# A change to a kernel

A Trainium2 kernel in Tile for eight cores. Each change is traced through the code before it is run; then its result is given, and at the end why.

## The inputs

From the reference program:

~~~python
kernel_name = 'mk_vit_tower_d1_tok_img1024_r4_df9e49'
~~~

The reference program's inputs, by name, type and shape, before any split over the cores:

~~~text
x: bfloat16 [64, 3, 224, 224]
L0_tok_W: bfloat16 [256, 768]
L0_tok_b: bfloat16 [256]
L0_attn_log_A: bfloat16 [256]
L0_attn_W_B: bfloat16 [256, 256]
L0_attn_b_B: bfloat16 [256]
L0_attn_W_C: bfloat16 [256, 256]
L0_attn_b_C: bfloat16 [256]
L0_attn_W_D: bfloat16 [256, 256]
L0_attn_b_D: bfloat16 [256]
L0_attn_log_dt: bfloat16 [1]
L0_ffn_in_proj_w: bfloat16 [768, 256]
L0_ffn_in_proj_b: bfloat16 [768]
L0_ffn_out_proj_w: bfloat16 [256, 256]
L0_ffn_out_proj_b: bfloat16 [256]
L0_ffn_ln1_g: bfloat16 [256]
L0_ffn_ln1_b: bfloat16 [256]
L0_ffn_ln2_g: bfloat16 [256]
L0_ffn_ln2_b: bfloat16 [256]
L0_ffn_wg: bfloat16 [256, 8]
L0_ffn_w1: bfloat16 [8, 256, 1024]
L0_ffn_b1: bfloat16 [8, 1024]
L0_ffn_w2: bfloat16 [8, 1024, 256]
L0_ffn_b2: bfloat16 [8, 256]
~~~

## The kernel

This version passes the check below.

~~~python
import numpy as np
import concourse.bass as bass
import concourse.tile as tile
from concourse import mybir
from concourse.kernels.custom_comms.mesh import (
    tile_mesh_allgather_device,
    tile_mesh_alltoall_device,
)
F32, F16, BF = mybir.dt.float32, mybir.dt.float16, mybir.dt.bfloat16
AF, ALU, AX = mybir.ActivationFunctionType, mybir.AluOpType, mybir.AxisListType
G8 = [list(range(8))]
CAP, NT, NC, NP, NQ = 1568, 196, 26, 13, 208
EPS = 1e-5
GROUPS = [(0, 2), (2, 5), (5, 9), (9, 13)]
def input_shard_spec():
    ax = ("core_a", "core_b", "hbm")
    return {
        "x": (ax, None, None, None),
        "L0_ffn_w1": (ax, None, None),
        "L0_ffn_b1": (ax, None),
        "L0_ffn_w2": (ax, None, None),
        "L0_ffn_b2": (ax, None),
    }
def _consts():
    k = np.arange(128)[:, None]
    m = np.arange(128)[None, :]
    ident = k == m
    row = (k % 64) == (m % 64)
    first = row & (k < 64) & (m >= 64)
    tri = (k < 64) & (k < m % 64)
    dup = (k < 64) & (k == m % 64)
    blk = (k // 64) == (m // 64)
    e01 = (k < 2) & (m >= 0)
    f16 = np.concatenate([ident, row, first, tri, dup, blk, e01, e01, e01, e01], 1).astype(np.float16)
    tab = np.zeros((8, 32), np.float32)
    for c in range(8):
        tab[c, 0:13] = [1.0 if 26 * c + 2 * t < NT else 0.0 for t in range(13)]
        tab[c, 16:24] = [1.0 if cc < c else 0.0 for cc in range(8)]
    return f16, tab
def kernel(tc, ins, outs):
    nc = tc.nc
    V, S, P, T, Q = nc.vector, nc.scalar, nc.gpsimd, nc.tensor, nc.sync
    ins = {k: v[:] for k, v in ins.items()}
    out = outs[0][:]
    big_np, tab_np = _consts()
    big_d = nc.inline_tensor(big_np, name="cst_big")
    tab_d = nc.inline_tensor(tab_np, name="cst_tab")
    hsnd = nc.dram_tensor("hsnd", [8, 8, NC, 256], BF)
    hrcv = nc.dram_tensor("hrcv", [8, 8, NC, 256], BF)
    gdr = nc.dram_tensor("gdr", [4, 32, 128], F16)
    pid = nc.sync.partition_id()
    with tc.sbuf_pool(name="const", bufs=1) as cp:
        A = tc.tile_pool(name="pa", bufs=1)
        ap_ = A.__enter__()
        big = cp.tile([128, 1280], F16, name="big")
        S.dma_start(out=big[:, 0:128], in_=big_d[:, 0:128])
        x = ins["x"]
        xt = []
        for t in range(3):
            n = 3 if t < 2 else 2
            X = ap_.tile([126, 3584], BF, name=f"X{t}")
            xsrc = x[3 * t:3 * t + n].rearrange("i c (gh pr) w -> (i c gh) (pr w)", pr=16)
            for h in range(2):
                Q.dma_start(out=X[0:n * 42, h * 1792:(h + 1) * 1792], in_=xsrc[:, h * 1792:(h + 1) * 1792])
            xt.append(X)
            if t == 0:
                Wsb = ap_.tile([128, 2, 768], BF, name="Wsb")
                S.dma_start(out=Wsb[:], in_=ins["L0_tok_W"].rearrange("(h p) k -> p h k", p=128))
                S.dma_start(out=big[:, 128:1280], in_=big_d[:, 128:1280])
        ident = big[:, 0:128]
        mrow = big[:, 128:256]
        mfirst = big[:, 256:384]
        mtri = big[:, 384:512]
        mdup = big[:, 512:640]
        mblk = big[:, 640:768]
        e01 = big[:, 768:1280]
        def load_rows(name, key, rows, pool=cp):
            t = pool.tile([128, rows // 128, ins[key].shape[-1]], BF, name=name)
            Q.dma_start(out=t[:], in_=ins[key].rearrange("(h p) k -> p h k", p=128))
            return t
        br = cp.tile([128, 3, 256], BF, name="br")
        P.memset(br[:], 0.0)
        def brow(slot, r, key):
            S.dma_start(out=br[r:r + 1, slot, :], in_=ins[key].unsqueeze(0))
        def col(name, key, n, eng):
            t = cp.tile([128, n // 128], BF, name=name)
            src = ins[key]
            src = src if src.ndim == 1 else src[0]
            eng.dma_start(out=t[:], in_=src.rearrange("(h p) -> p h", p=128))
            return t
        def bcast(name, key, n):
            t = cp.tile([128, n], BF, name=name)
            S.dma_start(out=t[:], in_=ins[key].unsqueeze(0).partition_broadcast(128))
            return t
        brow(0, 0, "L0_tok_b")
        brow(1, 0, "L0_attn_b_B")
        brow(2, 0, "L0_attn_b_C")
        brow(2, 1, "L0_attn_b_D")
        ldt = bcast("ldt", "L0_attn_log_dt", 1)
        WB = load_rows("WB", "L0_attn_W_B", 256, ap_)
        WC = load_rows("WC", "L0_attn_W_C", 256, ap_)
        WD = load_rows("WD", "L0_attn_W_D", 256, ap_)
        lAc = col("lAc", "L0_attn_log_A", 256, S)
        b2b = bcast("b2b", "L0_ffn_ln2_b", 256)
        w1 = ap_.tile([128, 2, 1024], BF, name="w1")
        Q.dma_start(out=w1[:], in_=ins["L0_ffn_w1"][0].rearrange("(h p) k -> p h k", p=128))
        w2 = ap_.tile([128, 8, 256], BF, name="w2")
        Q.dma_start(out=w2[:], in_=ins["L0_ffn_w2"][0].rearrange("(h p) k -> p h k", p=128))
        WI = load_rows("WI", "L0_ffn_in_proj_w", 768, ap_)
        WO = load_rows("WO", "L0_ffn_out_proj_w", 256, ap_)
        WG = load_rows("WG", "L0_ffn_wg", 256)
        g1b = bcast("g1b", "L0_ffn_ln1_g", 256)
        b1b = bcast("b1b", "L0_ffn_ln1_b", 256)
        g2b = bcast("g2b", "L0_ffn_ln2_g", 256)
        g1c = col("g1c", "L0_ffn_ln1_g", 256, Q)
        b1nc = col("b1nc", "L0_ffn_ln1_b", 256, Q)
        inb = col("inb", "L0_ffn_in_proj_b", 768, Q)
        eb1 = col("eb1", "L0_ffn_b1", 1024, Q)
        eb2 = col("eb2", "L0_ffn_b2", 256, Q)
        bO = col("bO", "L0_ffn_out_proj_b", 256, Q)
        tab = cp.tile([128, 32], F32, name="tab")
        Q.dma_start(out=tab[:], in_=tab_d[bass.ds(pid, 1), :].partition_broadcast(128))
        identb = cp.tile([128, 128], BF, name="identb")
        V.tensor_copy(out=identb[:], in_=ident)
        nidentb = cp.tile([128, 128], BF, name="nidentb")
        V.tensor_scalar(nidentb[:], ident, -1.0, None, op0=ALU.mult)
        mh = cp.tile([128, 4], F32, name="mh")
        V.memset(mh[:], -0.5)
        def ln_scalars(pool, mv, n, w, tag, std=None):
            r = pool.tile([128, 3, 4], F32, tag=tag, name=tag)
            V.tensor_scalar(r[:n, 2, 0:w], mv[:, :, 1], EPS, None, op0=ALU.add)
            P.tensor_tensor(out=r[:n, 0, 0:w], in0=r[:n, 2, 0:w], in1=mh[:n, 0:w], op=ALU.pow)
            V.scalar_tensor_tensor(r[:n, 1, 0:w], mv[:, :, 0], -1.0, r[:n, 0, 0:w], op0=ALU.mult, op1=ALU.mult)
            if std is not None:
                V.tensor_tensor(out=std, in0=r[:n, 2, 0:w], in1=r[:n, 0, 0:w], op=ALU.mult)
            return r
        Vb = cp.tile([128, NC, 2, 128], F16, name="Vb")
        P.memset(Vb[:], 0.0)
        oh = cp.tile([128, 16, 8], F16, name="oh")
        pref = cp.tile([128, 8], F32, name="pref")
        for e in range(8):
            P.memset(pref[:, e:e + 1], float(8 - e))
        gmp = []
        for g in range(4):
            gt = cp.tile([128, 16, 8], F16, name=f"gmp{g}")
            P.memset(gt[:], 0.0)
            gmp.append(gt)
        zr = cp.tile([128, 64, 2, NC], F16, name="zr")
        hh = cp.tile([128, NP, 256], BF, name="hh")
        W12 = cp.tile([128, 8, 514], F16, name="W12")
        WIT = cp.tile([128, 2, 768], BF, name="WIT")
        WOT = cp.tile([128, 2, 256], BF, name="WOT")
        wgs = cp.tile([128, 2, 8], F16, name="wgs")
        wgb = cp.tile([128, 8], F32, name="wgb")
        obr = cp.tile([128, 2], F32, name="obr")
        B12 = cp.tile([128, 4, 256], F16, name="B12")
        inb32 = cp.tile([128, 6], F32, name="inb32")
        g1c32 = cp.tile([128, 2], F32, name="g1c32")
        with tc.psum_pool(name="psa", bufs=3) as ps, tc.tile_pool(name="wk", bufs=3) as wp:
            def tp(dt=BF):
                return ps.tile([128, 1024], dt, tag="tp", name="tp")
            def mm():
                return ps.tile([128, 512], F32, tag="mm", name="mm", bufs=5)
            WT = ap_.tile([128, 3, 2, 256], BF, name="WT")
            XT = ap_.tile([128, 2, 4768], BF, name="XT")
            V.memset(XT[:, :, 4704:4768], 0.0)
            for q, js in ((0, (0, 1)), (1, (2,))):
                t = tp()
                for a, j in enumerate(js):
                    for h in range(2):
                        for e in range(2):
                            o = ((a * 2 + h) * 2 + e) * 128
                            T.transpose(t[:, o:o + 128], Wsb[:, e, j * 256 + h * 128:j * 256 + h * 128 + 128], identb[:])
                S.copy(out=WT[:, js[0]:js[-1] + 1].rearrange("p j h e -> p (j h e)"), in_=t[:, 0:len(js) * 512])
            def patches(t):
                n = 126 if t < 2 else 84
                XR = ap_.tile([126, 2, 14, 128], BF, name=f"XR{t}")
                for h in range(2):
                    V.tensor_copy(out=XR[:n, h].rearrange("p g (r c) -> p g r c", r=8),
                                  in_=xt[t][:n, h * 1792:(h + 1) * 1792].rearrange("p (r g c) -> p g r c", r=8, g=14))
                for h in range(2):
                    for b in range(2):
                        pt = tp()
                        for w in range(7):
                            T.transpose(pt[:, w * n:(w + 1) * n], XR[:n, h, b * 7 + w, :], identb[:n, :n])
                        dst = XT[:, h, t * 1764:t * 1764 + n * 14].rearrange("p (a g) -> p a g", g=14)[:, :, b * 7:b * 7 + 7]
                        S.copy(out=dst, in_=pt[:, 0:7 * n].rearrange("p (g a) -> p a g", g=7))
            def transposed(dst, src, ro, scale=None):
                for k in range(2):
                    pt = tp()
                    for r in range(ro):
                        T.transpose(pt[:, r * 128:(r + 1) * 128], src[:, r, k * 128:(k + 1) * 128], identb[:])
                    if scale is not None:
                        V.tensor_scalar(dst[:, k, :], pt[:, :ro * 128], scale, None, op0=ALU.mult)
                    else:
                        S.copy(out=dst[:, k, :], in_=pt[:, :ro * 128])
            WBT = ap_.tile([128, 2, 256], BF, name="WBT")
            WDT = ap_.tile([128, 2, 256], BF, name="WDT")
            WCT = ap_.tile([128, 2, 256], F16, name="WCT")
            coef = ap_.tile([128, 2, 2 * NQ], F32, name="coef")
            dt = cp.tile([128, 1], F32, name="dt")
            Ab = cp.tile([128, 2], F32, name="Ab")
            def ssm_weights():
                S.activation(out=dt[:], in_=ldt[:], func=AF.Exp)
                S.activation(out=Ab[:], in_=lAc[:], func=AF.Exp)
                V.tensor_scalar(Ab[:], Ab[:], dt[:], None, op0=ALU.mult)
                S.activation(out=Ab[:], in_=Ab[:], func=AF.Exp, scale=-1.0)
                P.memset(coef[:], 0.0)
                for h in range(2):
                    for i in range(2):
                        c = coef[:, h, i * NQ + 1:(i + 1) * NQ]
                        V.tensor_scalar(c, c, Ab[:, h:h + 1], None, op0=ALU.add)
                transposed(WBT, WB, 2)
                transposed(WDT, WD, 2)
                transposed(WCT, WC, 2, dt[:])
            u = ap_.tile([104, 8, 2, 256], F16, name="u")
            st1 = ap_.tile([104, 8, 2, 2], F32, name="st1")
            std1 = ap_.tile([104, 8, 2], F32, name="std1")
            dstd = ap_.tile([104, 8, 2, 104], F16, name="dstd")
            uT = ap_.tile([128, 2, 8, NQ], F16, name="uT")
            xs = ap_.tile([128, 2, 8, NQ], F16, name="xs")
            zsend = ap_.tile([128, 8, 8, 2, NC], F16, name="zsend")
            hs = ap_.tile([104, 8, 2, 256], BF, name="hs")
            def stats(dst_mv, src, n):
                b6 = wp.tile([128, 6], F32, tag="b6", name="b6", bufs=4)
                V.bn_stats(out=b6[:n, :], in_=src)
                V.bn_aggr(out=dst_mv, in_=b6[:n, :])
            def embed(img):
                m = mm()
                for hf in range(2):
                    o = m[:104, hf * 256:(hf + 1) * 256]
                    T.matmul(o, lhsT=e01[:, 0:104], rhs=br[:, 0, :], start=True, stop=False)
                    for k in range(6):
                        j, h = k % 3, k // 3
                        c0 = img * 588 + hf * 312 + j
                        T.matmul(o, lhsT=XT[:, h, c0:c0 + 310:3], rhs=WT[:, j, h, :], start=False, stop=(k == 5))
                for hf in range(2):
                    o = m[:104, hf * 256:(hf + 1) * 256]
                    stats(st1[:, img, hf, :], o, 104)
                r = ln_scalars(wp, st1[:, img], 104, 2, "ra", std1[:, img, :])
                for hf in range(2):
                    S.activation(out=u[:, img, hf, :], in_=m[:104, hf * 256:(hf + 1) * 256], func=AF.Identity, scale=r[:104, 0, hf:hf + 1], bias=r[:104, 1, hf:hf + 1])
                for hf in range(2):
                    P.tensor_scalar(dstd[:, img, hf, :], ident[:104, :104], std1[:, img, hf:hf + 1], None, op0=ALU.mult)
                t = tp(F16)
                for k in range(2):
                    for hf in range(2):
                        T.transpose(t[:, k * NQ + hf * 104:k * NQ + hf * 104 + 104], u[:, img, hf, k * 128:(k + 1) * 128], ident[:104, :104])
                V.tensor_copy(out=uT[:, :, img, :], in_=t[:, 0:2 * NQ].rearrange("p (k n) -> p k n", k=2))
            def scan(b):
                for h in range(2):
                    m = mm()
                    T.matmul(m[:, 0:2 * NQ], lhsT=br[:, 1, h * 128:(h + 1) * 128], rhs=e01[:, 0:2 * NQ], start=True, stop=False)
                    for k in range(2):
                        T.matmul(m[:, 0:2 * NQ], lhsT=WBT[:, k, h * 128:(h + 1) * 128], rhs=uT[:, k, 2 * b:2 * b + 2, :].rearrange("p a n -> p (a n)"), start=False, stop=(k == 1))
                    V.tensor_tensor_scan(out=xs[:, h, 2 * b:2 * b + 2, :].rearrange("p a n -> p (a n)"), data0=coef[:, h, :], data1=m[:, 0:2 * NQ], initial=0.0, op0=ALU.mult, op1=ALU.add)
            def ssm_out(img):
                m = mm()
                mv = wp.tile([104, 2, 2], F32, tag="mv", name="mv")
                for hf in range(2):
                    o = m[:104, hf * 256:(hf + 1) * 256]
                    n0 = hf * 104
                    T.matmul(o, lhsT=e01[:, 0:104], rhs=br[:, 2, :], start=True, stop=False)
                    T.matmul(o, lhsT=dstd[:, img, hf, :], rhs=u[:, img, hf, :], start=False, stop=False)
                    for k in range(2):
                        T.matmul(o, lhsT=uT[:, k, img, n0:n0 + 104], rhs=WDT[:, k, :], start=False, stop=False)
                    for k in range(2):
                        T.matmul(o, lhsT=xs[:, k, img, n0:n0 + 104], rhs=WCT[:, k, :], start=False, stop=(k == 1))
                for hf in range(2):
                    stats(mv[:, hf, :], m[:104, hf * 256:(hf + 1) * 256], 104)
                r = ln_scalars(wp, mv[:], 104, 2, "ra")
                zs = wp.tile([104, 2, 256], F16, tag="zs", name="zs")
                for hf in range(2):
                    S.activation(out=zs[:, hf, :], in_=m[:104, hf * 256:(hf + 1) * 256], func=AF.Identity, scale=r[:104, 0, hf:hf + 1], bias=r[:104, 1, hf:hf + 1])
                tt = tp(F16)
                for k in range(2):
                    for hf in range(2):
                        T.transpose(tt[:, k * NQ + hf * 104:k * NQ + hf * 104 + 104], zs[:, hf, k * 128:(k + 1) * 128], ident[:104, :104])
                V.tensor_copy(out=zsend[:, :, img].rearrange("p c k n -> p k c n"), in_=tt[:, 0:2 * NQ].rearrange("p (k c n) -> p k c n", k=2, c=8))
                for hf in range(2):
                    S.activation(out=hs[:, img, hf, :], in_=m[:104, hf * 256:(hf + 1) * 256], func=AF.Identity, bias=st1[:, img, hf, 0:1])
                    Q.dma_start(out=hsnd[4 * hf:4 * hf + 4, img], in_=hs[:, img, hf, :])
            def merged():
                V.tensor_copy(out=inb32[:], in_=inb[:])
                V.tensor_copy(out=g1c32[:], in_=g1c[:])
                w1T = ap_.tile([128, 8, 256], BF, name="w1T")
                for q in range(2):
                    t = tp()
                    for k in range(2):
                        for f in range(4):
                            T.transpose(t[:, f * 256 + k * 128:f * 256 + k * 128 + 128], w1[:, k, (q * 4 + f) * 128:(q * 4 + f + 1) * 128], identb[:])
                    S.copy(out=w1T[:, q * 4:q * 4 + 4, :].rearrange("p f d -> p (f d)"), in_=t[:])
                w12m = ap_.tile([128, 514], F16, name="w12m")
                for k in range(2):
                    m = mm()
                    for f in range(8):
                        T.matmul(m[:, 0:256], lhsT=w1T[:, f, k * 128:(k + 1) * 128], rhs=w2[:, f, :], start=(f == 0), stop=(f == 7))
                    V.tensor_scalar(w12m[:, k * 256:(k + 1) * 256], m[:, 0:256], g1c32[:, k:k + 1], None, op0=ALU.mult)
                hb = mm()
                for f in range(8):
                    for k in range(2):
                        T.matmul(hb[:, f:f + 1], lhsT=w1[:, k, f * 128:(f + 1) * 128], rhs=b1nc[:, k:k + 1], start=(k == 0), stop=(k == 1))
                hbT = ap_.tile([128, 8], BF, name="hbT")
                V.tensor_tensor(out=hbT[:], in0=hb[:, 0:8], in1=eb1[:], op=ALU.add)
                for d in range(2):
                    for f in range(8):
                        T.matmul(hb[:, 16 + d:17 + d], lhsT=w2[:, f, d * 128:(d + 1) * 128], rhs=hbT[:, f:f + 1], start=(f == 0), stop=(f == 7))
                V.tensor_tensor(out=w12m[:, 512:514], in0=hb[:, 16:18], in1=eb2[:], op=ALU.add)
                tile_mesh_allgather_device(tc, W12[:], w12m[:], "R p f -> S p R f", replica_groups=G8)
            def attention_weights():
                transposed(WIT, WI, 6)
                transposed(WOT, WO, 2)
                m = mm()
                for f in range(2):
                    for k in range(2):
                        T.matmul(m[:, f:f + 1], lhsT=WOT[:, k, f * 128:(f + 1) * 128], rhs=inb[:, 4 + k:5 + k], start=(k == 0), stop=(k == 1))
                V.tensor_tensor(out=obr[:], in0=m[:, 0:2], in1=bO[:], op=ALU.add)
                for k in range(2):
                    V.tensor_scalar(wgs[:, k, :], WG[:, k, :], g1c32[:, k:k + 1], None, op0=ALU.mult)
                m = mm()
                for k in range(2):
                    T.matmul(m[:, 0:8], lhsT=b1nc[:, k:k + 1].to_broadcast([128, 128]), rhs=WG[:, k, :], start=(k == 0), stop=(k == 1))
                V.tensor_copy(out=wgb[:], in_=m[:, 0:8])
            patches(0)
            for n in range(12):
                if n % 3 == 1 and n < 6:
                    patches(n // 3 + 1)
                if n < 8:
                    embed(n)
                if n == 0:
                    ssm_weights()
                if n % 2 == 0 and 2 <= n < 10:
                    scan(n // 2 - 1)
                if n >= 4:
                    ssm_out(n - 4)
                if n == 5:
                    merged()
                if n == 7:
                    attention_weights()
            tile_mesh_alltoall_device(tc, zr[:].rearrange("p (r l) k n -> p r (l k n)", r=8), zsend[:].rearrange("p c l k n -> p c (l k n)"), replica_groups=G8)
            b12t = ap_.tile([128, 2, 4, 128], F16, name="b12t")
            P.memset(b12t[:], 0.0)
            for d in range(2):
                for t in range(4):
                    P.tensor_copy(out=b12t[:, d, t, t * 8:t * 8 + 8], in_=W12[:, :, 512 + d])
            bt = tp(F16)
            for t in range(4):
                for d in range(2):
                    T.transpose(bt[:, t * 256 + d * 128:t * 256 + d * 128 + 128], b12t[:, d, t, :], ident)
            S.copy(out=B12[:].rearrange("p t d -> p (t d)"), in_=bt[:])
            hin, hout = hsnd[:].rearrange("s l n d -> s (l n d)"), hrcv[:].rearrange("s l n d -> s (l n d)")
            tile_mesh_alltoall_device(tc, hout, hin, "R S F -> S R F", replica_groups=G8)
            for n2 in range(2):
                Q.dma_start(out=hh[n2 * 64:n2 * 64 + 64], in_=hrcv[:].rearrange("r l (t two) d -> two (r l) t d", two=2)[n2])
        A.__exit__(None, None, None)
        with tc.tile_pool(name="pc", bufs=1) as cc, tc.tile_pool(name="wc", bufs=2) as wc, tc.psum_pool(name="psc", bufs=2) as ps:
            def tp16():
                return ps.tile([128, 1024], F16, tag="tp", name="tp16")
            def mm():
                return ps.tile([128, 512], F32, tag="mm", name="mm", bufs=4)
            zl = cc.tile([128, 2, NC, 64], F16, name="zl")
            QT = cc.tile([128, 2, NP * 128], F16, name="QT")
            KT = cc.tile([128, 2, NP * 128], F16, name="KT")
            z1T = cc.tile([128, NP, 2, 128], F16, name="z1T")
            y1 = cc.tile([128, NP, 256], F16, name="y1")
            moe = cc.tile([128, NP, 256], F16, name="moe")
            def inputs(g):
                a, b = GROUPS[g]
                np_ = b - a
                W = np_ * 128
                cols = slice(a * 128, b * 128)
                zv = zr[:].rearrange("p l k n -> p k n l")
                for dst, f0, eng in ((QT, 0, 0), (KT, 2, 1)):
                    for f in range(2):
                        m = mm()
                        for k in range(2):
                            T.matmul(m[:, 0:W], lhsT=WIT[:, k, (f0 + f) * 128:(f0 + f + 1) * 128], rhs=zv[:, k, 2 * a:2 * b], start=(k == 0), stop=(k == 1))
                        if eng == 0:
                            S.activation(out=dst[:, f, cols], in_=m[:, 0:W], func=AF.Identity, bias=inb32[:, f0 + f:f0 + f + 1])
                        else:
                            V.tensor_scalar(dst[:, f, cols], m[:, 0:W], inb32[:, f0 + f:f0 + f + 1], None, op0=ALU.add)
                for n0 in range(2 * a, 2 * b, 4):
                    nn = min(4, 2 * b - n0)
                    m = mm()
                    for n in range(nn):
                        for h2 in range(2):
                            for k in range(2):
                                T.matmul(m[h2 * 64:h2 * 64 + 64, n * 128:(n + 1) * 128], lhsT=zr[:, :, k, n0 + n],
                                         rhs=WIT[:, k, 512:768].rearrange("p (a h d) -> p h a d", a=2, h=2)[:, h2], start=(k == 0), stop=(k == 1))
                    for h2 in range(2):
                        pr = slice(h2 * 64, h2 * 64 + 64)
                        (S.copy if h2 else V.tensor_copy)(out=Vb[pr, n0:n0 + nn, :, h2 * 64:h2 * 64 + 64], in_=m[pr, 0:nn * 128].rearrange("p (n a d) -> p n a d", n=nn, a=2))
            def scores(g):
                a, b = GROUPS[g]
                np_ = b - a
                W = np_ * 128
                sc = ps.tile([128, 2, 512], F32, tag="sc", name="sc", bufs=1)
                for t in range(np_):
                    for n2 in range(2):
                        c0 = (a + t) * 128 + n2 * 64
                        for hp in range(2):
                            for h2 in range(2):
                                pr = slice(h2 * 64, h2 * 64 + 64)
                                T.matmul(sc[n2 * 64:n2 * 64 + 64, h2, (t * 2 + hp) * 64:(t * 2 + hp) * 64 + 64], lhsT=QT[pr, hp, c0:c0 + 64], rhs=KT[pr, hp, c0:c0 + 64], start=True, stop=True)
                mx = wc.tile([128, 2, 8], F32, tag="mx", name="mx")
                sv = sc[:, :, 0:W].rearrange("p h (a m) -> p h a m", m=64)
                V.tensor_reduce(out=mx[:, :, 0:2 * np_], in_=sv, axis=AX.X, op=ALU.max)
                sub = wc.tile([128, 2, 512], F32, tag="sub", name="sub")
                V.tensor_tensor(out=sub[:, :, 0:W].rearrange("p h (a m) -> p h a m", m=64), in0=sv, in1=mx[:, :, 0:2 * np_].unsqueeze(3).to_broadcast([128, 2, 2 * np_, 64]), op=ALU.subtract)
                ex = wc.tile([128, 8, 2, 64], F16, tag="ex", name="ex")
                S.activation(out=ex[:, 0:2 * np_].rearrange("p a h m -> p h a m"), in_=sub[:, :, 0:W].rearrange("p h (a m) -> p h a m", m=64), func=AF.Exp, scale=0.125)
                sm = wc.tile([128, 8, 2], F32, tag="sm", name="sm")
                V.tensor_reduce(out=sm[:, 0:2 * np_], in_=ex[:, 0:2 * np_], axis=AX.X, op=ALU.add)
                V.reciprocal(out=sm[:, 0:2 * np_], in_=sm[:, 0:2 * np_])
                P.tensor_tensor(out=ex[:, 0:2 * np_], in0=ex[:, 0:2 * np_], in1=sm[:, 0:2 * np_].unsqueeze(3).to_broadcast([128, 2 * np_, 2, 64]), op=ALU.mult)
                return ex
            def values(g, ex):
                a, b = GROUPS[g]
                np_ = b - a
                W = np_ * 128
                pt = tp16()
                for q in range(2 * np_):
                    T.transpose(pt[:, q * 128:q * 128 + 128], ex[:, q].rearrange("p h m -> p (h m)"), ident)
                PT = wc.tile([128, 4, 2, 128], F16, tag="PT", name="PT")
                V.tensor_copy(out=PT[:, 0:np_].rearrange("p t a l -> p (t a l)"), in_=pt[:, 0:np_ * 256])
                OT = wc.tile([128, 2, 512], F16, tag="OT", name="OT")
                for hp in range(2):
                    ot = mm()
                    for t in range(np_):
                        for n2 in range(2):
                            T.matmul(ot[:, t * 128 + n2 * 64:t * 128 + n2 * 64 + 64], lhsT=Vb[:, 2 * (a + t) + n2, hp, :], rhs=PT[:, t, hp, n2 * 64:n2 * 64 + 64], start=True, stop=True)
                    S.copy(out=OT[:, hp, 0:W], in_=ot[:, 0:W])
                return OT
            def project(g, OT):
                a, b = GROUPS[g]
                np_ = b - a
                zv = zr[:].rearrange("p l k n -> p k n l")
                for k in range(2):
                    S.activation(out=zl[:, k, 2 * a:2 * b, :], in_=zv[:, k, 2 * a:2 * b], func=AF.Identity, bias=obr[:, k:k + 1])
                for t0 in range(0, np_, 2):
                    tn = min(2, np_ - t0)
                    ao = mm()
                    mv = wc.tile([128, 2, 2], F32, tag="mv", name="mvc")
                    for t in range(t0, t0 + tn):
                        o = ao[:, (t - t0) * 256:(t - t0) * 256 + 256]
                        for k in range(2):
                            T.matmul(o[:, k * 128:(k + 1) * 128], lhsT=zl[:, k, 2 * (a + t):2 * (a + t) + 2, :].rearrange("p n l -> p (n l)"), rhs=ident, start=(k == 0), stop=False)
                        for k in range(2):
                            T.matmul(o, lhsT=OT[:, k, t * 128:(t + 1) * 128], rhs=WOT[:, k, :], start=False, stop=(k == 1))
                    for t in range(t0, t0 + tn):
                        o = ao[:, (t - t0) * 256:(t - t0) * 256 + 256]
                        b6 = wc.tile([128, 6], F32, tag="b6", name="b6c", bufs=4)
                        V.bn_stats(out=b6[:], in_=o)
                        V.bn_aggr(out=mv[:, t - t0, :], in_=b6[:])
                    r = ln_scalars(wc, mv[:, 0:tn], 128, tn, "rc")
                    pz = tp16()
                    for t in range(t0, t0 + tn):
                        z1 = wc.tile([128, 256], F16, tag="z1", name="z1", bufs=6)
                        S.activation(out=z1[:], in_=ao[:, (t - t0) * 256:(t - t0) * 256 + 256], func=AF.Identity, scale=r[:, 0, t - t0:t - t0 + 1], bias=r[:, 1, t - t0:t - t0 + 1])
                        for k in range(2):
                            T.transpose(pz[:, (t - t0) * 256 + k * 128:(t - t0) * 256 + k * 128 + 128], z1[:, k * 128:(k + 1) * 128], ident)
                        P.tensor_tensor(out=y1[:, a + t, :], in0=z1[:], in1=g1b[:], op=ALU.mult)
                        P.tensor_tensor(out=y1[:, a + t, :], in0=y1[:, a + t, :], in1=b1b[:], op=ALU.add)
                    V.tensor_copy(out=z1T[:, a + t0:a + t0 + tn].rearrange("p t k n -> p (t k n)"), in_=pz[:, 0:tn * 256])
            def gating(g):
                a, b = GROUPS[g]
                np_ = b - a
                m = mm()
                for t in range(np_):
                    for k in range(2):
                        T.matmul(m[:, t * 8:t * 8 + 8], lhsT=z1T[:, a + t, k, :], rhs=wgs[:, k, :], start=(k == 0), stop=(k == 1))
                lgs = wc.tile([128, 4, 8], F32, tag="lgs", name="lgs")[:, 0:np_]
                V.tensor_tensor(out=lgs, in0=m[:, 0:np_ * 8].rearrange("p (t e) -> p t e", e=8), in1=wgb[:].unsqueeze(1).to_broadcast([128, np_, 8]), op=ALU.add)
                gm = wc.tile([128, 4], F32, tag="gm", name="gm")[:, 0:np_]
                gmb = gm.unsqueeze(2).to_broadcast([128, np_, 8])
                V.tensor_reduce(out=gm, in_=lgs, axis=AX.X, op=ALU.max)
                V.tensor_tensor(out=lgs, in0=lgs, in1=gmb, op=ALU.subtract)
                eq = wc.tile([128, 4, 8], F32, tag="eq", name="eq")[:, 0:np_]
                V.scalar_tensor_tensor(eq, lgs, 0.0, pref[:].unsqueeze(1).to_broadcast([128, np_, 8]), op0=ALU.is_ge, op1=ALU.mult)
                S.activation(out=lgs, in_=lgs, func=AF.Exp)
                gate = wc.tile([128, 4], F32, tag="gate", name="gate")[:, 0:np_]
                V.tensor_reduce(out=gate, in_=lgs, axis=AX.X, op=ALU.add)
                V.reciprocal(out=gate, in_=gate)
                V.tensor_reduce(out=gm, in_=eq, axis=AX.X, op=ALU.max)
                V.tensor_tensor(out=eq, in0=eq, in1=gmb, op=ALU.is_equal)
                V.tensor_tensor(out=oh[:, a:b, :], in0=eq, in1=tab[:, a:b].unsqueeze(2).to_broadcast([128, np_, 8]), op=ALU.mult)
                V.tensor_tensor(out=gmp[g][:, 0:np_, :], in0=oh[:, a:b, :], in1=gate.unsqueeze(2).to_broadcast([128, np_, 8]), op=ALU.mult)
                gt = tp16()
                T.transpose(gt[:, 0:128], gmp[g][:].rearrange("p t e -> p (t e)"), ident)
                gT = wc.tile([128, 128], F16, tag="gT", name="gT")
                V.tensor_copy(out=gT[:], in_=gt[:, 0:128])
                Q.dma_start(out=gdr[g, 0:np_ * 8], in_=gT[0:np_ * 8, :])
                gb = wc.tile([128, 4, 8, 128], F16, tag="gb", name="gb")
                Q.dma_start(out=gb[:, 0:np_].rearrange("p t e n -> p (t e n)"), in_=gdr[g:g + 1, 0:np_ * 8].rearrange("o a n -> o (a n)").partition_broadcast(128))
                return gT, gb
            def experts(g, gT, gb):
                a, b = GROUPS[g]
                for t in range(b - a):
                    xg = wc.tile([128, 8, 2, 128], F16, tag="xg", name="xg", bufs=3)
                    V.tensor_tensor(out=xg[:].rearrange("p e k n -> p k e n"), in0=z1T[:, a + t].unsqueeze(2).to_broadcast([128, 2, 8, 128]),
                                      in1=gb[:, t].unsqueeze(1).to_broadcast([128, 2, 8, 128]), op=ALU.mult)
                    m = mm()
                    o = m[:, 0:256]
                    T.matmul(o, lhsT=gT[:], rhs=B12[:, t, :], start=True, stop=False)
                    for e in range(8):
                        for k in range(2):
                            T.matmul(o, lhsT=xg[:, e, k, :], rhs=W12[:, e, k * 256:(k + 1) * 256], start=False, stop=(e == 7 and k == 1))
                    S.copy(out=moe[:, a + t, :], in_=o)
                V.tensor_tensor(out=hh[:, a:b, :], in0=hh[:, a:b, :], in1=b2b[:].unsqueeze(1).to_broadcast([128, b - a, 256]), op=ALU.add)
            call = cc.tile([128, 8, 8], F16, name="call")
            def counts():
                m = mm()
                for t in range(NP):
                    T.matmul(m[:, 0:8], lhsT=mrow, rhs=oh[:, t, :], start=(t == 0), stop=(t == NP - 1))
                cnt = cc.tile([128, 8], F16, name="cnt")
                V.tensor_copy(out=cnt[:], in_=m[:, 0:8])
                tile_mesh_allgather_device(tc, call[:], cnt[:], "R p f -> S p R f", replica_groups=G8)
            def keeps():
                loc = mm()
                lv = loc[:, 0:104].rearrange("p (t e) -> p t e", e=8)
                T.matmul(loc[:, 0:104], lhsT=mfirst, rhs=oh[:, 0:NP].rearrange("p t e -> p (t e)"), start=True, stop=False)
                for t in range(NP - 1):
                    T.matmul(lv[:, t + 1:, :], lhsT=mrow, rhs=oh[:, t:t + 1, :].to_broadcast([128, NP - 1 - t, 8]), start=False, stop=False)
                ccm = cc.tile([128, 8, 8], F16, name="ccm")
                V.tensor_tensor(out=ccm[:], in0=call[:], in1=tab[:, 16:24].unsqueeze(2).to_broadcast([128, 8, 8]), op=ALU.mult)
                for c in range(8):
                    T.matmul(lv, lhsT=mtri, rhs=call[:, c:c + 1, :].to_broadcast([128, NP, 8]), start=False, stop=False)
                for c in range(8):
                    T.matmul(lv, lhsT=mdup, rhs=ccm[:, c:c + 1, :].to_broadcast([128, NP, 8]), start=False, stop=(c == 7))
                kq = cc.tile([128, NP, 8], F32, name="kq")
                V.scalar_tensor_tensor(kq[:], lv, float(CAP), oh[:, 0:NP], op0=ALU.is_lt, op1=ALU.mult)
                kp = cc.tile([128, NP], F32, name="kp")
                V.tensor_reduce(out=kp[:], in_=kq[:], axis=AX.X, op=ALU.add)
                return kp
            EX, O, G = {}, {}, {}
            inputs(0)
            inputs(1)
            EX[0] = scores(0)
            for n in range(1, 7):
                if n + 1 < 4:
                    inputs(n + 1)
                if n < 4:
                    EX[n] = scores(n)
                if 0 <= n - 1 < 4:
                    O[n - 1] = values(n - 1, EX[n - 1])
                    project(n - 1, O[n - 1])
                    G[n - 1] = gating(n - 1)
                    if n - 1 == 3:
                        counts()
                if 0 <= n - 3 < 4:
                    experts(n - 3, *G[n - 3])
            kp = keeps()
            every = cc.tile([128, 8, NP, 256], BF, name="every")
            ob = cc.tile([128, NP, 256], BF, name="ob")
            ov = out.rearrange("l (m two) d -> two l m d", two=2)
            for g, (a, b) in enumerate(GROUPS):
                np_ = b - a
                mv = wc.tile([128, 4, 2], F32, tag="mvd", name="mvd")
                vs = []
                for t in range(a, b):
                    v = wc.tile([128, 256], F32, tag="v", name="v", bufs=6)
                    V.scalar_tensor_tensor(v[:], moe[:, t, :], kp[:, t:t + 1], y1[:, t, :], op0=ALU.mult, op1=ALU.add)
                    b6 = wc.tile([128, 6], F32, tag="b6", name="b6d", bufs=4)
                    V.bn_stats(out=b6[:], in_=v[:])
                    V.bn_aggr(out=mv[:, t - a, :], in_=b6[:])
                    vs.append(v)
                r = ln_scalars(wc, mv[:, 0:np_], 128, np_, "rd")
                for t in range(a, b):
                    y = wc.tile([128, 256], BF, tag="y", name="y", bufs=4)
                    S.activation(out=y[:], in_=vs[t - a][:], func=AF.Identity, scale=r[:, 0, t - a:t - a + 1], bias=r[:, 1, t - a:t - a + 1])
                    V.tensor_tensor(out=y[:], in0=y[:], in1=g2b[:], op=ALU.mult)
                    V.tensor_tensor(out=ob[:, t, :], in0=y[:], in1=hh[:, t, :], op=ALU.add)
                tile_mesh_allgather_device(tc, every[:, :, a:b, :].rearrange("p c t d -> p c (t d)"), ob[:, a:b, :].rearrange("p t d -> p (t d)"), "R p f -> S p R f", replica_groups=G8)
                for c in range(8):
                    w = min(b, 7) if c == 7 else b
                    for n2 in range(2):
                        if w > a:
                            (Q if n2 else S).dma_start(out=ov[n2, :, c * NP + a:c * NP + w], in_=every[n2 * 64:n2 * 64 + 64, c, a:w, :])
~~~

## The check

Each version is built for the chip and then run in the instruction-level simulator with its race detector on. The run must end, and the outputs must be finite and agree with the reference within bounds. A version can fail by a data race, a semaphore race, a deadlock, NaN or inf, wrong values, a read of memory that it has not written, or a refusal by the build. The simulator fills memory that was never written with NaN and refuses most reads of bytes that still belong to an earlier tile. Tile gives a tile its slot at its first write; tiles of one tag take their slots in the order in which the code first writes them, while other ready work may be reordered; a deadlock over slots is found when the kernel is built. The race detector takes semaphore waits and drains, with what follows from them, as order. Queue order serves between TensorE's matmuls and transposes, except in the row-tile case below; on another engine it does not order a compute instruction's write after an earlier compute instruction's read, whatever the distance. It also counts as data races, when nothing orders them, two engines on one PSUM bank and 32-partition quadrant, reads included; two matmuls from different row tiles of one tiling mode into one bank and quadrant; and two Pool instructions in which different Q7 cores both read or both write the same 16 partitions, the cores being counted from each operand's start partition. A wait on an engine's compute instruction covers its earlier compute instructions. Most reads of SBUF or PSUM bytes last written under another tensor's name are refused, padding included.

## Change 1, to the kernel above

~~~diff
--- before.py
+++ after.py
@@ -172,19 +172,22 @@
                             o = ((a * 2 + h) * 2 + e) * 128
                             T.transpose(t[:, o:o + 128], Wsb[:, e, j * 256 + h * 128:j * 256 + h * 128 + 128], identb[:])
                 S.copy(out=WT[:, js[0]:js[-1] + 1].rearrange("p j h e -> p (j h e)"), in_=t[:, 0:len(js) * 512])
-            def patches(t):
+            XR = []
+            for t in range(3):
                 n = 126 if t < 2 else 84
-                XR = ap_.tile([126, 2, 14, 128], BF, name=f"XR{t}")
+                xr = ap_.tile([126, 2, 14, 128], BF, name=f"XR{t}")
                 for h in range(2):
-                    V.tensor_copy(out=XR[:n, h].rearrange("p g (r c) -> p g r c", r=8),
+                    V.tensor_copy(out=xr[:n, h].rearrange("p g (r c) -> p g r c", r=8),
                                   in_=xt[t][:n, h * 1792:(h + 1) * 1792].rearrange("p (r g c) -> p g r c", r=8, g=14))
-                for h in range(2):
-                    for b in range(2):
-                        pt = tp()
-                        for w in range(7):
-                            T.transpose(pt[:, w * n:(w + 1) * n], XR[:n, h, b * 7 + w, :], identb[:n, :n])
-                        dst = XT[:, h, t * 1764:t * 1764 + n * 14].rearrange("p (a g) -> p a g", g=14)[:, :, b * 7:b * 7 + 7]
-                        S.copy(out=dst, in_=pt[:, 0:7 * n].rearrange("p (g a) -> p a g", g=7))
+                XR.append(xr)
+            def patches(t, h):
+                n = 126 if t < 2 else 84
+                for b in range(2):
+                    pt = tp()
+                    for w in range(7):
+                        T.transpose(pt[:, w * n:(w + 1) * n], XR[t][:n, h, b * 7 + w, :], identb[:n, :n])
+                    dst = XT[:, h, t * 1764:t * 1764 + n * 14].rearrange("p (a g) -> p a g", g=14)[:, :, b * 7:b * 7 + 7]
+                    (V.tensor_copy if b and t == 0 else S.copy)(out=dst, in_=pt[:, 0:7 * n].rearrange("p (g a) -> p a g", g=7))
             def transposed(dst, src, ro, scale=None):
                 for k in range(2):
                     pt = tp()
@@ -225,7 +228,7 @@
                 b6 = wp.tile([128, 6], F32, tag="b6", name="b6", bufs=4)
                 V.bn_stats(out=b6[:n, :], in_=src)
                 V.bn_aggr(out=dst_mv, in_=b6[:n, :])
-            def embed(img):
+            def embed_a(img):
                 m = mm()
                 for hf in range(2):
                     o = m[:104, hf * 256:(hf + 1) * 256]
@@ -242,6 +245,7 @@
                     S.activation(out=u[:, img, hf, :], in_=m[:104, hf * 256:(hf + 1) * 256], func=AF.Identity, scale=r[:104, 0, hf:hf + 1], bias=r[:104, 1, hf:hf + 1])
                 for hf in range(2):
                     P.tensor_scalar(dstd[:, img, hf, :], ident[:104, :104], std1[:, img, hf:hf + 1], None, op0=ALU.mult)
+            def embed_b(img):
                 t = tp(F16)
                 for k in range(2):
                     for hf in range(2):
@@ -254,7 +258,8 @@
                     for k in range(2):
                         T.matmul(m[:, 0:2 * NQ], lhsT=WBT[:, k, h * 128:(h + 1) * 128], rhs=uT[:, k, 2 * b:2 * b + 2, :].rearrange("p a n -> p (a n)"), start=False, stop=(k == 1))
                     V.tensor_tensor_scan(out=xs[:, h, 2 * b:2 * b + 2, :].rearrange("p a n -> p (a n)"), data0=coef[:, h, :], data1=m[:, 0:2 * NQ], initial=0.0, op0=ALU.mult, op1=ALU.add)
-            def ssm_out(img):
+            ZS = {}
+            def out_a(img):
                 m = mm()
                 mv = wp.tile([104, 2, 2], F32, tag="mv", name="mv")
                 for hf in range(2):
@@ -272,17 +277,19 @@
                 zs = wp.tile([104, 2, 256], F16, tag="zs", name="zs")
                 for hf in range(2):
                     S.activation(out=zs[:, hf, :], in_=m[:104, hf * 256:(hf + 1) * 256], func=AF.Identity, scale=r[:104, 0, hf:hf + 1], bias=r[:104, 1, hf:hf + 1])
+                for hf in range(2):
+                    S.activation(out=hs[:, img, hf, :], in_=m[:104, hf * 256:(hf + 1) * 256], func=AF.Identity, bias=st1[:, img, hf, 0:1])
+                    Q.dma_start(out=hsnd[4 * hf:4 * hf + 4, img], in_=hs[:, img, hf, :])
+                ZS[img] = zs
+            def out_b(img):
+                zs = ZS[img]
                 tt = tp(F16)
                 for k in range(2):
                     for hf in range(2):
                         T.transpose(tt[:, k * NQ + hf * 104:k * NQ + hf * 104 + 104], zs[:, hf, k * 128:(k + 1) * 128], ident[:104, :104])
                 V.tensor_copy(out=zsend[:, :, img].rearrange("p c k n -> p k c n"), in_=tt[:, 0:2 * NQ].rearrange("p (k c n) -> p k c n", k=2, c=8))
-                for hf in range(2):
-                    S.activation(out=hs[:, img, hf, :], in_=m[:104, hf * 256:(hf + 1) * 256], func=AF.Identity, bias=st1[:, img, hf, 0:1])
-                    Q.dma_start(out=hsnd[4 * hf:4 * hf + 4, img], in_=hs[:, img, hf, :])
+            w12m = ap_.tile([128, 514], F16, name="w12m")
             def merged():
-                V.tensor_copy(out=inb32[:], in_=inb[:])
-                V.tensor_copy(out=g1c32[:], in_=g1c[:])
                 w1T = ap_.tile([128, 8, 256], BF, name="w1T")
                 for q in range(2):
                     t = tp()
@@ -290,7 +297,6 @@
                         for f in range(4):
                             T.transpose(t[:, f * 256 + k * 128:f * 256 + k * 128 + 128], w1[:, k, (q * 4 + f) * 128:(q * 4 + f + 1) * 128], identb[:])
                     S.copy(out=w1T[:, q * 4:q * 4 + 4, :].rearrange("p f d -> p (f d)"), in_=t[:])
-                w12m = ap_.tile([128, 514], F16, name="w12m")
                 for k in range(2):
                     m = mm()
                     for f in range(8):
@@ -306,8 +312,9 @@
                     for f in range(8):
                         T.matmul(hb[:, 16 + d:17 + d], lhsT=w2[:, f, d * 128:(d + 1) * 128], rhs=hbT[:, f:f + 1], start=(f == 0), stop=(f == 7))
                 V.tensor_tensor(out=w12m[:, 512:514], in0=hb[:, 16:18], in1=eb2[:], op=ALU.add)
-                tile_mesh_allgather_device(tc, W12[:], w12m[:], "R p f -> S p R f", replica_groups=G8)
             def attention_weights():
+                V.tensor_copy(out=inb32[:], in_=inb[:])
+                V.tensor_copy(out=g1c32[:], in_=g1c[:])
                 transposed(WIT, WI, 6)
                 transposed(WOT, WO, 2)
                 m = mm()
@@ -321,23 +328,35 @@
                 for k in range(2):
                     T.matmul(m[:, 0:8], lhsT=b1nc[:, k:k + 1].to_broadcast([128, 128]), rhs=WG[:, k, :], start=(k == 0), stop=(k == 1))
                 V.tensor_copy(out=wgb[:], in_=m[:, 0:8])
-            patches(0)
-            for n in range(12):
-                if n % 3 == 1 and n < 6:
-                    patches(n // 3 + 1)
-                if n < 8:
-                    embed(n)
-                if n == 0:
-                    ssm_weights()
-                if n % 2 == 0 and 2 <= n < 10:
-                    scan(n // 2 - 1)
-                if n >= 4:
-                    ssm_out(n - 4)
-                if n == 5:
-                    merged()
-                if n == 7:
-                    attention_weights()
+            with tc.manual_schedule(engines={mybir.EngineType.PE}):
+                patches(0, 0)
+                patches(0, 1)
+                for n in range(9):
+                    if n < 8:
+                        embed_a(n)
+                    if n == 0:
+                        ssm_weights()
+                    if n < 2:
+                        patches(1, n)
+                    elif 3 <= n < 5:
+                        patches(2, n - 3)
+                    if n >= 4:
+                        out_b(n - 4)
+                    if n >= 1:
+                        embed_b(n - 1)
+                    if n >= 3:
+                        out_a(n - 3)
+                    if n >= 2 and n % 2 == 0:
+                        scan(n // 2 - 1)
+                out_b(5)
+                attention_weights()
+                out_a(6)
+                out_a(7)
+                out_b(6)
+                out_b(7)
+                merged()
             tile_mesh_alltoall_device(tc, zr[:].rearrange("p (r l) k n -> p r (l k n)", r=8), zsend[:].rearrange("p c l k n -> p c (l k n)"), replica_groups=G8)
+            tile_mesh_allgather_device(tc, W12[:], w12m[:], "R p f -> S p R f", replica_groups=G8)
             b12t = ap_.tile([128, 2, 4, 128], F16, name="b12t")
             P.memset(b12t[:], 0.0)
             for d in range(2):
~~~

### Trace

1. Hunks in order.
 - `patches(t)` splits. XR0..XR2 are filled up front by VectorE, then `patches(t, h)` transposes one half through two `tp` tiles. The b=1 copies of t=0 move from ScalarE to VectorE. Touches XR, XT, tag `tp`.
 - `embed` becomes `embed_a` (tag `mm`, u, st1, std1, dstd) and `embed_b` (tag `tp`, uT).
 - `ssm_out` becomes `out_a` (tag `mm`, `zs`, hs, hsnd) and `out_b` (tag `tp`, zsend), with `ZS` carrying the tile.
 - `w12m` is allocated outside `merged`. The `inb32` and `g1c32` copies move to `attention_weights`.
 - The main loop is rewritten under `tc.manual_schedule(engines={mybir.EngineType.PE})`, with merged last.
 - The W12 allgather moves from `merged` to after the zr all-to-all.

2. Are the three `xr` tiles distinct in a pool of one buffer? They carry `name=f"XR{t}"`. The passing code keeps `X0..X2` live together from one variable `X`, and four `gmp` tiles live together from one variable `gt`, each pool having bufs=1. The name therefore separates the slots. The bytes are those of the earlier version, since it also made XR0, XR1 and XR2. Each write `xr[:n, h]` covers all 14x128 of its half, and both halves are written before any transpose of that XR.

3. Legality of `(V.tensor_copy if b and t == 0 else S.copy)(out=dst, in_=...)`. VectorE may read PSUM at any dtype, and the output is bf16 SBUF. There is one PSUM input, so the two-PSUM-input rule is not met. The source is one `tp` tile of 1024 bf16 = 2 KiB, one bank. VectorE reads that tile while ScalarE may read the b=0 tile, which lies in another bank. Transposes write counts of n=126 or 84, both even, at even starts w*126 and w*84, so each pair is a whole aligned word. The largest column is 882 of 1024.

4. Does any embed read XT before its patches? The read is `XT[:, h, c0:c0 + 310:3]` with c0 = 588*img + 312*hf + j. The last column is 588*img + 312 + 2 + 309 = 588*img + 623, which is 36 columns into the next image. Patches t=0 fill 0..1763, t=1 fill 1764..3527, t=2 fill 3528..4703.
 - img 0: up to 623, both halves h written by `patches(0, 0)` and `patches(0, 1)`.
 - img 1: up to 1211, still t=0.
 - img 2: up to 1799, which needs t=1. `patches(1, 0)` runs at n=0 and `patches(1, 1)` at n=1; `embed_a(2)` comes at n=2.
 - img 4: up to 2975, t=1 only, so its place before `patches(2, 1)` in the n=4 trip does no harm.
 - img 5: up to 3563, needs t=2, issued at n=3 and n=4, before n=5.
 - img 7: up to 4739, where 4704..4767 come from `V.memset(XT[:, :, 4704:4768], 0.0)`.
 Every producer precedes its reader in code, so the dependency is recorded as read after write.

5. Loop by hand for the split halves.
 - n=0: embed_a(0), ssm_weights, patches(1,0).
 - n=1: embed_a(1), patches(1,1), embed_b(0).
 - n=2: embed_a(2), embed_b(1), scan(0). scan(0) reads uT of images 0 and 1, both just written.
 - n=3: embed_a(3), patches(2,0), embed_b(2), out_a(0). xs of image 0 came from scan(0).
 - n=4: embed_a(4), patches(2,1), out_b(0), embed_b(3), out_a(1), scan(1) on images 2 and 3.
 - n=6: embed_a(6), out_b(2), embed_b(5), out_a(3), scan(2) on 4 and 5.
 - n=7: embed_a(7), out_b(3), embed_b(6), out_a(4).
 - n=8: out_b(4), embed_b(7), out_a(5), scan(3) on 6 and 7.
 - Tail: out_b(5), attention_weights, out_a(6), out_a(7), out_b(6), out_b(7), merged.
 All eight images pass through embed_a, embed_b, out_a and out_b exactly once, and out_a(6) and out_a(7) follow scan(3). zsend is complete over `img` 0..7.

6. Can the fixed TensorE order deadlock on slots? `tp` has 3 slots and `mm` 5, eight banks in all.
 - A `tp` tile is released by a ScalarE or VectorE copy needing only that tile and SBUF data, such as dt for WCT, from earlier code.
 - An embed_a `mm` tile is released by stats and the two activations, with `ra` from VectorE and Pool. embed_b's later transposes read u, not m, so m does not wait on them.
 - An out_a tile is released by the zs and hs activations. The hs one needs `st1`, written by embed_a of that image three trips earlier. Moving hs ahead of the transposes only shortens the hold.
 - `zs` has 3 slots from `wk`. A slot is freed by out_b. At n=4, out_b(0) precedes out_a(1); in the tail zs 6 and 7 are both live, two of three. out_a(6) needs the slot of zs 3, freed by out_b(3) at n=7.
 - `hb` in merged waits for hbT on VectorE, which needs only earlier matmuls.
 No release depends on a TensorE instruction behind the one that waits.

7. Did the moved copies lose a writer? `g1c32` is now written at the top of `attention_weights`, which reads it for `wgs`. `merged` reads it for w12m and is called afterwards. `inb32` is first read in `inputs`, later still. attention_weights reads `inb` itself for obr.

8. Accumulation bits. In embed_a, m holds two groups in one bank; the second `start=True` comes after the first group's k=5, so the first is finished. The Trainium skill's PSUM page says `first_mm` clears bits and leaves data, so the finished half survives. The same holds for out_a. For hb, the eight column groups run one after another before columns 16 and 17. Fixed program order on TensorE can only help here.

9. The moved allgather. `tile_mesh_allgather_device(tc, W12[:], w12m[:], ...)` sits after the zr call and before `P.tensor_copy(out=b12t..., in_=W12[:, :, 512 + d])`. Its source w12m has columns 0:512 and 512:514 written in merged, under the same name, and lives in `ap_` until `A.__exit__`. W12 and zr lie in `cp` with no earlier tenant. Every core makes the calls in the same order. The inside of the collectives and of `manual_schedule` is not printed; nothing printed conflicts with the new order.

10. Weighing. No hunk leaves a reader before its writer, no slot cycle appears, and operands stay legal. The riskiest new access is `embed_a(2)` reading 36 columns of the next patch group, closed by `patches(1, n)` under `if n < 2`; next is the zs slot reuse, closed by `out_b(n - 4)` ahead of `out_a(n - 3)`. The remaining doubt lies in the unprinted scheduler option and collectives. The forecast is a pass.

Verdict before the run: it passes the check (chance of passing: 85 in 100).

### Result

The version passed the check.

## Why change 1 passed

A near version read memory that it had not written, or went out of bounds:

~~~text
concourse.bass_interp.WorkerFailure: Worker process crashed during simulation: 1 (exit code 1), 2 (exit code 1), 3 (exit code 1), 4 (exit code 1), 5 (exit code 1), 6 (exit code 1), 7 (exit code 1), 8 (exit code 1)
Worker 1 raised RuntimeError: Attempt to read data for sbuf tensor g1c32_200 (id: 53) accessed memory that's uninitialized
(The other workers' errors are in this exception's `raised`, and on stderr.)
~~~

From that version to this one:

~~~diff
--- before.py
+++ after.py
@@ -291,6 +291,4 @@
             w12m = ap_.tile([128, 514], F16, name="w12m")
             def merged():
-                V.tensor_copy(out=inb32[:], in_=inb[:])
-                V.tensor_copy(out=g1c32[:], in_=g1c[:])
                 w1T = ap_.tile([128, 8, 256], BF, name="w1T")
                 for q in range(2):
@@ -316,4 +314,6 @@
                 V.tensor_tensor(out=w12m[:, 512:514], in0=hb[:, 16:18], in1=eb2[:], op=ALU.add)
             def attention_weights():
+                V.tensor_copy(out=inb32[:], in_=inb[:])
+                V.tensor_copy(out=g1c32[:], in_=g1c[:])
                 transposed(WIT, WI, 6)
                 transposed(WOT, WO, 2)
@@ -337,6 +337,8 @@
                     if n == 0:
                         ssm_weights()
-                    if 1 <= n < 5:
-                        patches((n + 1) // 2, (n + 1) % 2)
+                    if n < 2:
+                        patches(1, n)
+                    elif 3 <= n < 5:
+                        patches(2, n - 3)
                     if n >= 4:
                         out_b(n - 4)
~~~

The easiest place to break is `g1c32` once `merged()` is called last. `attention_weights` reads it for `wgs`, and `merged` reads it again for `w12m`. The line that keeps this right is `V.tensor_copy(out=g1c32[:], in_=g1c[:])`, now at the top of `attention_weights`, ahead of both readers in code order.

The near version kept that copy inside `merged()`, so the `wgs` read had no earlier writer to depend on. Its message names `g1c32_200` as read while uninitialized, which pins this pair of lines. The rule is the check's own: a version can fail by a read of memory that it has not written, as this VectorE read of `g1c32` did.

The near version's last hunk likely carried a second fault, which the message does not name. It put `patches(1, 1)` at n=2, after `embed_a(2)`. That embed reads up to column 588*2 + 312 + 2 + 309 = 1799, while t=0 fills only 0 to 1763, so 36 columns of half h=1 had no writer yet. Now `if n < 2: patches(1, n)` fills both halves before n=2. Why the run stopped on `g1c32` first is not shown; the `wgs` operation had no recorded dependency on a later writer, so it was likely free to run early.

On a chip. No chip run of this version is shown, and a pass in the simulator leaves that open.

The trace in hindsight. The forecast was right. Step 7 decided it: it placed the `g1c32` copy ahead of `wgs` and of `w12m`, the fault the near version's run shows. Step 4 closed the other ordering, with 1799 and the 36 columns recounted correctly; columns 3563 and 4739 also hold. The slot counts of step 6 hold: zs 6 takes the slot of zs 3, freed by `out_b(3)` at n=7. Step 9 left the collectives' inside and `manual_schedule` open, as unprinted; the result settles that doubt for the simulator only.

To carry over. When a block that also fills a shared constant is moved later in a kernel, list every reader of that constant and check that its write still comes first in code order. When a producer is split into halves, recount the last column each consumer reads against the half issued before it.
